# A change to a kernel

A Trainium2 kernel in raw Bass. Each change is traced through the code before it is run; then its result is given, and at the end why.

## The kernel

This version passes the check below. Parts that the changes do not touch are left out, as marked.

~~~python
from contextlib import ExitStack
import concourse.bass as bass
from concourse import mybir
F32 = mybir.dt.float32
F32R = mybir.dt.float32r
I32 = mybir.dt.int32
ALU = mybir.AluOpType
ACT = mybir.ActivationFunctionType
AX = mybir.AxisListType.X
P = 128
NEG = -1e30
SLOPE = 0.2
EPS = 1e-5
def at_least(eng, sem, value):
    if not isinstance(value, int) or value > 0:
        eng.wait_ge(sem, value)
def pause(eng, sem, value, own):
    if not isinstance(value, int) or value > 0:
        eng.wait_ge(sem, value)
        eng.sem_inc(own, 1)
class Steps:
    def __init__(self, eng, sem, per):
        self.eng, self.sem, self.per, self.base, self.k = eng, sem, per, 0, 0
    def unit(self, n):
        assert self.k in (0, self.per), self.k
        self.base, self.k = n * self.per, 0
    def done(self, instruction):
        self.k += 1
        instruction.then_inc(self.sem, 1)
    def wait(self):
        self.eng.wait_ge(self.sem, self.base + self.k)
def graph_net(nc, x, adj, w_proj, w_att, b_att, attn_w, attn_b, w1, b1, w2, b2, g1, beta1, g2, beta2, out):
    B, N, D = x.shape
    H, K2 = w_att.shape
    HK = K2 // 2
    L, _, F = w1.shape
    NT = B * N // P
    GPT = P // N
    KD = D // P
    CF = F // P
# ... lines 41 to 46 left out
    WC = D + 2 * H
    HC = HK + 1
    RING = 2
# ... lines 50 to 52 left out
    res_d = nc.dram_tensor("first_block_out", (P, NT, D), F32, kind="Internal").ap()
    act_d = nc.dram_tensor("second_block_in", (P, NT, D), F32, kind="Internal").ap()
# ... lines 55 to 57 left out
    with ctx:
        def sb(name, shape, dt=F32, where=None):
            return (where or ctx).enter_context(nc.sbuf_tensor(name, shape, dt))
        def sem(name):
            return ctx.enter_context(nc.semaphore(name))
        bank = [ctx.enter_context(nc.psum_tensor(f"bank{i}", [P, 512], F32)) for i in range(8)]
        ident = sb("ident", [P, P])
        node_of = sb("node_of", [P, N])
        same_graph = sb("same_graph", [P, P])
        minus_half = sb("minus_half", [P, TG])
        w1_hi, w1_lo = (sb(n, [P, L, KD, F], F32R) for n in ("w1_hi", "w1_lo"))
        w2_hi, w2_lo = (sb(n, [P, L, CF, D], F32R) for n in ("w2_hi", "w2_lo"))
        b1_col = sb("b1_col", [P, L, CF])
        g1_row, c1_row, g2_row, beta2_row = (sb(n, [P, L, D]) for n in ("g1_row", "c1_row", "g2_row", "beta2_row"))
        att_row = sb("att_row", [P, L, 2, D])
# ... lines 73 to 75 left out
        wcat_hi, wcat_lo = (sb(n, [P, KD, WC], F32R, where=projection) for n in ("wcat_hi", "wcat_lo"))
        batt_row = sb("batt_row", [P, H], where=projection)
        with setup:
            stage = sb("stage", [P, 2, KD * F], where=setup)
            wcat = sb("wcat", [P, KD, WC], where=setup)
            watt_row = sb("watt_row", [P, 2, H, HK], where=setup)
            prod = sb("prod", [P, H, HK], where=setup)
            b1_raw = sb("b1_raw", [P, L, CF], where=setup)
            g1_col, beta1_col = (sb(n, [P, L, KD], where=setup) for n in ("g1_col", "beta1_col"))
            b2_row = sb("b2_row", [P, L, D], where=setup)
            s_w = [sem(f"stage_loaded{i}") for i in range(2)]
            s_col, s_rows, s_cat = sem("columns_loaded"), sem("rows_loaded"), sem("wcat_loaded")
            s_fill, s_const = sem("consts_filled"), sem("consts_made")
            s_bias, s_scaled = sem("bias_products"), sem("weights_scaled")
            s_hi, s_lo, s_su = sem("weight_hi"), sem("weight_lo"), sem("setup_vector")
            s_b1, s_same = sem("bias_kept"), sem("same_graph_made")
# ... lines 92 to 94 left out
            def _(sp):
                with nc.allow_non_contiguous_dma(reason="small columns"):
                    for k in range(KD):
                        sp.dma_start(wcat[:, k, 0:D], w_proj[k * P:(k + 1) * P, :]).then_inc(s_cat, 16)
                    for i in range(2):
                        sp.dma_start(watt_row[:, i], w_att[:, i * HK:(i + 1) * HK].rearrange("(a h) k -> a h k", a=1)
                                     .broadcast_to([P, H, HK])).then_inc(s_cat, 16)
# ... lines 102 to 104 left out
                    for n, (l, which) in enumerate(JOBS):
                        if n >= 2:
                            sp.wait_ge(s_lo, n - 1 + 1)
                        if which == 1:
                            sp.dma_start(stage[:, n % 2, :].rearrange("p (c f) -> p c f", c=KD),
# ... lines 110 to 114 left out
            def _(pool):
                pool.memset(ident[:], 0.0).then_inc(s_fill, 1)
                pool.memset(node_of[:], 0.0).then_inc(s_fill, 1)
                pool.memset(minus_half[:], -0.5).then_inc(s_const, 1)
                pool.wait_ge(s_fill, 2)
                pool.affine_select(out=ident[:], in_=ident[:], compare_op=ALU.not_equal, fill=1.0, base=0,
# ... lines 121 to 126 left out
                with nc.allow_non_contiguous_dma(reason="broadcast rows"):
                    for l in range(L):
                        for dst, src in ((g1_row, g1), (c1_row, beta1), (g2_row, g2), (beta2_row, beta2), (b2_row, b2)):
                            pool.dma_start(dst[:, l, :], row(src[l], D)).then_inc(s_rows, 16)
                        pool.dma_start(att_row[:, l].rearrange("p a d -> p (a d)"), row(attn_w[l], 2 * D)).then_inc(s_rows, 16)
                    pool.dma_start(attb_row[:], row(attn_b, L)).then_inc(s_rows, 16)
                    pool.dma_start(batt_row[:], row(b_att, H)).then_inc(s_rows, 16)
                pool.wait_ge(s_rows, 16 * (6 * L + 2))
                pool.tensor_tensor(c1_row[:], c1_row[:], b2_row[:], ALU.add).then_inc(s_const, 1)
            @blk.tensor
            def _(pe):
                pe.wait_ge(s_col, 48)
                for l in range(L):
                    n = 2 * l
                    pe.wait_ge(s_w[0], 16 * (l + 1))
                    for c in range(CF):
                        for k in range(KD):
                            mm = pe.matmul(bank[0][:, l * CF + c:l * CF + c + 1],
                                           stage[:, n % 2, k * F + c * P:k * F + (c + 1) * P], beta1_col[:, l, k:k + 1],
                                           start=(k == 0), stop=(k == KD - 1))
                    mm.then_inc(s_bias, 1)
            @blk.scalar
            def _(act):
                act.wait_ge(s_su, 2 * KD * 2)
                act.copy(wcat_hi[:], wcat[:]).then_inc(s_hi, 1)
                for n, (l, which) in enumerate(JOBS):
                    if which == 1:
                        act.wait_ge(s_scaled, (l + 1) * KD)
                        act.copy(w1_hi[:, l].rearrange("p c f -> p (c f)"), stage[:, n % 2, :]).then_inc(s_hi, 1)
                    else:
                        act.wait_ge(s_w[1], 16 * (l + 1))
                        act.copy(w2_hi[:, l].rearrange("p c f -> p (c f)"), stage[:, n % 2, :]).then_inc(s_hi, 1)
            @blk.vector
            def _(dve):
                dve.memset(same_graph[:], 0.0).then_inc(s_same, 1)
                dve.wait_ge(s_same, 1)
                for g in range(GPT):
                    dve.memset(same_graph[g * N:(g + 1) * N, g * N:(g + 1) * N], 1.0).then_inc(s_same, 1)
                dve.wait_ge(s_cat, 16 * (KD + 2))
                done = 0
                for k in range(KD):
                    for i in range(2):
                        if done:
                            dve.wait_ge(s_su, done)
                        dve.tensor_tensor(prod[:], wcat[:, k, 0:D].rearrange("p (h k) -> p h k", h=H), watt_row[:, i],
                                          ALU.mult).then_inc(s_su, 1)
                        dve.wait_ge(s_su, done + 1)
                        dve.tensor_reduce(wcat[:, k, D + i * H:D + (i + 1) * H], prod[:], AX, ALU.add).then_inc(s_su, 1)
                        done += 2
                dve.wait_ge(s_hi, 1)
                dve.tensor_tensor(wcat_lo[:], wcat[:], wcat_hi[:].bitcast(F32), ALU.subtract).then_inc(s_lo, 1)
                dve.wait_ge(s_col, 48)
                for n, (l, which) in enumerate(JOBS):
                    if which == 1:
                        dve.wait_ge(s_bias, l + 1)
                        dve.tensor_tensor(b1_col[:, l], bank[0][:, l * CF:(l + 1) * CF], b1_raw[:, l], ALU.add).then_inc(s_b1, 1)
                        for k in range(KD):
                            w = stage[:, n % 2, k * F:(k + 1) * F]
                            dve.tensor_scalar(w, w, g1_col[:, l, k:k + 1], None, ALU.mult).then_inc(s_scaled, 1)
                        dve.wait_ge(s_scaled, (l + 1) * KD)
                        hi, lo = w1_hi, w1_lo
                    else:
                        hi, lo = w2_hi, w2_lo
                    dve.wait_ge(s_hi, n + 2)
                    dve.tensor_tensor(lo[:, l].rearrange("p c f -> p (c f)"), stage[:, n % 2, :],
                                      hi[:, l].rearrange("p c f -> p (c f)").bitcast(F32), ALU.subtract).then_inc(s_lo, 1)
                dve.wait_ge(s_lo, len(JOBS) + 1)
        first = ExitStack()
        with first:
            XR = 16
            xin = sb("xin", [P, XR, D], where=first)
            adjin = sb("adjin", [P, XR, N], I32, where=first)
            hrelu = sb("hrelu", [P, 2, D], where=first)
            hT_hi, hT_lo = (sb(n, [P, 2, D], F32R, where=first) for n in ("hT_hi", "hT_lo"))
            xh = sb("xh", [P, 4, H, HC], where=first)
            a_src = sb("a_src", [P, 4, H], where=first)
            a_dst = sb("a_dst", [P, 4, H], where=first)
            dst_diag = sb("dst_diag", [P, 2, H, N], where=first)
            no_edge = sb("no_edge", [P, N], where=first)
            masked, scored, leaky, shifted = (sb(n, [P, H, N], where=first) for n in ("masked", "scored", "leaky", "shifted"))
            top, top_s, top_l = (sb(n, [P, H], where=first) for n in ("top", "top_s", "top_l"))
            weights = sb("weights", [P, H, P], where=first)
            weights_T = sb("weights_T", [P, 2, H, P], where=first)
            inv = sb("inv", [P, H], where=first)
            headout = sb("headout", [P, D], where=first)
# ... lines 212 to 222 stand in the diff
            q_mv, q_rs, q_nmr, q_h = sem("q_mean_var"), sem("q_rstd"), sem("q_shift"), sem("q_h")
            q_tr, q_hi, q_lo = sem("q_hT"), sem("q_hT_hi"), sem("q_hT_lo")
# ... lines 225 to 233 stand in the diff
                with eng.Fori(HEAD // 4, NT // 4) as i:
                    for t in range(4):
                        step(i * 4 + t, t)
                for tau in range(NT, NT + LAG):
# ... lines 238 to 243 stand in the diff
                    pause(sp, q_ld, 32 * g, q_own_sp)
                    sp.dma_start(xin[:, part * 4:part * 4 + 4, :], x_v[:, bass.ts(g, 4), :]).then_inc(q_ld, 16)
                    sp.dma_start(adjin[:, part * 4:part * 4 + 4, :], adj_v[:, bass.ts(g, 4), :]).then_inc(q_ld, 16)
                def store_group(g, half):
                    pause(sp, q_res, 4 * g + 4, q_own_sp)
                    pause(sp, q_act, 4 * g + 4, q_own_sp)
                    pause(sp, q_st, 32 * g, q_own_sp)
                    sp.dma_start(res_d[:, bass.ts(g, 4), :], x_res[:, half * 4:half * 4 + 4, :]).then_inc(q_st, 16)
                    sp.dma_start(act_d[:, bass.ts(g, 4), :], x_act[:, half * 4:half * 4 + 4, :]).then_inc(q_st, 16)
                for g in range(4):
                    load_group(g, g)
                with sp.Fori(0, NG // 4 - 1) as i:
                    for part in range(4):
                        store_group(i * 4 + part, part % 2)
                        load_group(i * 4 + (part + 4), part)
                for g in range(NG - 4, NG):
                    store_group(g, g % 2)
                sp.wait_ge(q_st, 32 * NG)
            @blk.tensor
            def _(pe):
                def step(tau, t):
                    T, r = tau - 6, (t - 6)
                    if has(T):
                        pe.wait_ge(q_diag, T + 1)
# ... lines 268 to 289 stand in the diff
                        at_least(pe, q_xh, T - 1)
                        at_least(pe, q_asd, 2 * (T - 1))
                        for k in range(KD):
                            for p, (a, w) in enumerate(((hT_hi, wcat_hi), (hT_hi, wcat_lo), (hT_lo, wcat_hi))):
# ... lines 294 to 306 stand in the diff
                def step(tau, t):
                    T, r = tau - 3, (t - 3)
                    if has(T):
# ... lines 310 to 315 stand in the diff
                        at_least(act, q_ag, T - 1)
# ... lines 317 to 335 stand in the diff
                        at_least(act, q_wt, T)
                        if isinstance(T, int) and T == 0:
                            act.wait_ge(q_zero, 1)
# ... lines 339 to 364 stand in the diff
                        at_least(pool, q_d, T)
                        pool.tensor_tensor(scored[:], masked[:], a_src[:, r % 4, :].unsqueeze(2).broadcast_to([P, H, N]),
                                           ALU.add).then_inc(q_sc, 1)
                    T, r = tau - 5, (t - 5)
                    if has(T):
                        pool.wait_ge(q_asd, 2 * T + 2)
                        at_least(pool, q_bc, T - 1)
                        pool.tensor_tensor(dst_diag[:, r % 2], node_of[:].unsqueeze(1).broadcast_to([P, H, N]),
                                           a_dst[:, r % 4, :].unsqueeze(2).broadcast_to([P, H, N]), ALU.mult).then_inc(q_diag, 1)
                steps(pool, step)
            @blk.vector
# ... lines 376 to 463 stand in the diff
        with second:
            x_cur = sb("x_cur", [P, QG, TG, D], where=second)
            x_fin = sb("x_fin", [P, 2, TG, D], where=second)
            adj_raw = sb("adj_raw", [P, QG, TG, N], I32, where=second)
            mask = sb("mask", [P, QG, TG, N], where=second)
            mask_sum = sb("mask_sum", [P, TG, N], where=second)
            dots = sb("dots", [P, D], where=second)
            s_src, s_dst = (sb(n, [P, TG], where=second) for n in ("s_src", "s_dst"))
            src_b = sb("src_b", [P, TG], where=second)
            diag2 = sb("diag2", [P, TG, N], where=second)
            masked2, scored2, leaky2, shifted2 = (sb(n, [P, TG, N], where=second)
                                                  for n in ("masked2", "scored2", "leaky2", "shifted2"))
            top2, top2_s, top2_l = (sb(n, [P, TG], where=second) for n in ("top2", "top2_s", "top2_l"))
            attn = sb("attn", [P, TG, P], where=second)
            attn_T = sb("attn_T", [P, TG, P], where=second)
            row_sum, row_inv = (sb(n, [P, TG], where=second) for n in ("row_sum", "row_inv"))
            n_tok = sb("n_tok", [P, TG, D], where=second)
            nT_hi, nT_lo = (sb(n, [P, 2, KD, TOK], F32R, where=second) for n in ("nT_hi", "nT_lo"))
            base = sb("base", [P, 2, TG, D], where=second)
            hid = sb("hid", [P, RING, TOK], where=second)
            hid_hi, hid_lo = (sb(n, [P, RING, TOK], F32R, where=second) for n in ("hid_hi", "hid_lo"))
            y_tok = sb("y_tok", [P, 2, TG, D], where=second)
            st_a, st_f = (sb(n, [P, TG, 6], where=second) for n in ("st_a", "st_f"))
            mv_a, mv_f = (sb(n, [P, TG, 2], where=second) for n in ("mv_a", "mv_f"))
            ve_a, ve_f, rs_a, rs_f, nm_a, nm_f = (sb(n, [P, TG], where=second)
                                                  for n in ("ve_a", "ve_f", "rs_a", "rs_f", "nm_a", "nm_f"))
            HID, FF = (bank[0], bank[1]), (bank[2], bank[3])
            SPREAD, ATT_T = bank[4], bank[5]
            AGG = NT_B = (bank[6], bank[7])
            s_in = [sem(f"group_loaded{g}") for g in range(QG)]
            s_res = [sem(f"res_loaded{i}") for i in range(2)]
            s_out = [sem(f"group_stored{i}") for i in range(2)]
            s_own, s_own_sp, s_zero, s_scd = sem("vector_paused"), sem("sync_paused"), sem("attn_zeroed"), sem("scores_leaky")
            s_hid, s_gelu, s_split, s_ff = sem("hidden"), sem("gelu"), sem("hidden_split"), sem("ff_chunk")
            s_y = sem("ff_read")
            s_stf, s_mvf, s_rsf, s_nmf, s_yn = sem("y_stats"), sem("y_mean_var"), sem("y_rstd"), sem("y_shift"), sem("y_norm")
            s_x, s_fin = sem("x_new"), sem("out_ready")
            s_dots, s_dg = sem("dots_done"), sem("dst_diagonal")
            s_spread, s_sc, s_sh, s_at = sem("dst_spread"), sem("score_steps"), sem("shifted_ready"), sem("attn_ready")
            s_atT, s_atk, s_agg = sem("attn_T_ready"), sem("attn_T_kept"), sem("aggregated")
            s_inv, s_u, s_sta, s_mva = sem("row_sums"), sem("residual_a"), sem("a_stats"), sem("a_mean_var")
            s_rsa, s_nma, s_n = sem("a_rstd"), sem("a_shift"), sem("n_ready")
            s_nT, s_nhi, s_nlo, s_base = sem("nT"), sem("nT_hi_ready"), sem("nT_lo_ready"), sem("base_ready")
            blk = second.enter_context(nc.Block())
            def laps(eng, before, lap):
                before()
                with eng.Fori(0, LAPS - 1) as i:
                    lap(i, False)
                lap(LAPS - 1, True)
            def layer_group(s):
                return s % SLOTS // QG, s % QG
            @blk.sync
            def _(sp):
# ... lines 517 to 528 left out
                def refill(i, g, last):
                    if not last:
                        pause(sp, s_u, TG * (i * SLOTS + (L - 1) * QG + g + 1), s_own_sp)
                        load(i + 1, g)
                def put_out(i, g, last):
                    n = i * QG + g
                    pause(sp, s_fin, n + 3, s_own_sp)
                    sp.dma_start(out_v[:, bass.ts(n, TG), :], x_fin[:, g % 2]).then_inc(s_out[g % 2], 16)
                    pause(sp, s_out[g % 2], 16 * (i * (QG // 2) + g // 2 + 1), s_own_sp)
                    if g < 2:
                        load_res(i, g + 2)
                    elif not last:
                        load_res(i + 1, g - 2)
                def lap(i, last):
                    for g in range(3):
                        refill(i, g, last)
                    put_out(i, 0, last)
                    refill(i, 3, last)
                    for g in range(1, QG):
                        put_out(i, g, last)
                laps(sp, before, lap)
            @blk.tensor
            def _(pe):
                pe.sem_inc(s_ff, RING)
# ... lines 553 to 556 left out
                def turn_attn(V, s):
                    pe.wait_ge(s_at, GPT * (V + 1))
                    for t in range(TG):
                        mm = pe.transpose(ATT_T[:, t * P:(t + 1) * P], attn[:, t, :], ident[:])
                    mm.then_inc(s_atT, 1)
                def aggregate(V, s):
                    l, g = layer_group(s)
                    pe.wait_ge(s_atk, V + 1)
                    for t in range(TG):
                        mm = pe.matmul(AGG[t // 2][:, (t % 2) * D:(t % 2 + 1) * D], attn_T[:, t, :], x_cur[:, g, t, :],
                                       start=True, stop=True)
                    mm.then_inc(s_agg, 1)
                def turn_n(V, s):
                    for k in range(KD):
                        if k == 0:
                            pe.wait_ge(s_n, TG * (V + 1))
                        for t in range(TG):
                            mm = pe.transpose(NT_B[k][:, t * P:(t + 1) * P], n_tok[:, t, k * P:(k + 1) * P], ident[:])
                        mm.then_inc(s_nT, 1)
                def hidden(U, s, c):
                    l, g = layer_group(s)
                    if c == 0:
                        pe.wait_ge(s_nlo, KD * (U + 1))
                    pe.wait_ge(s_gelu, CF * U + c + 1)
                    for k in range(KD):
                        for p, (w, a) in enumerate(((w1_hi, nT_hi), (w1_hi, nT_lo), (w1_lo, nT_hi))):
                            mm = pe.matmul(HID[c % 2][:], w[:, l, k, c * P:(c + 1) * P], a[:, s % 2, k, :],
                                           start=(k == 0 and p == 0), stop=(k == KD - 1 and p == 2))
                    mm.then_inc(s_hid, 1)
                def output(U, s, c):
# ... lines 587 to 590 left out
                    for t in range(TG):
                        for p, (a, w) in enumerate(((hid_hi, w2_hi), (hid_hi, w2_lo), (hid_lo, w2_hi))):
                            mm = pe.matmul(FF[t // 2][:, (t % 2) * D:(t % 2 + 1) * D], a[:, c % RING, t * P:(t + 1) * P],
                                           w[:, l, c, :], start=(c == 0 and t % 2 == 0 and p == 0),
                                           stop=(c == CF - 1 and p == 2), skip_group_check=True)
                    mm.then_inc(s_ff, 1)
# ... lines 597 to 602 left out
                def lap(i, last):
                    for s in range(SLOTS):
                        U = i * SLOTS + s
                        nxt, nxt2 = not last or s + 1 < SLOTS, not last or s + 2 < SLOTS
# ... lines 607 to 622 left out
            def _(act):
                act.sem_inc(s_gelu, 2)
                def gelu(U, s, c):
# ... lines 626 to 629 left out
                    act.activation(hid_hi[:, c % RING, :], HID[c % 2][:], ACT.Gelu, bias=b1_col[:, l, c:c + 1]).then_inc(s_gelu, 1)
                def norm_y(U, par, ts):
                    for t in ts:
                        act.wait_ge(s_nmf, U + 1)
                        act.activation(y_tok[:, par, t, :], y_tok[:, par, t, :], ACT.Identity, bias=nm_f[:, t:t + 1],
                                       scale=rs_f[:, t:t + 1]).then_inc(s_yn, 1)
# ... lines 636 to 641 left out
                def keep_attn(V, s):
                    act.wait_ge(s_atT, V + 1)
                    at_least(act, s_agg, V)
                    act.copy(attn_T[:].rearrange("p t i -> p (t i)"), ATT_T[:]).then_inc(s_atk, 1)
                def norm_n(V, s):
                    act.wait_ge(s_nma, V + 1)
                    for t in range(TG):
                        act.activation(n_tok[:, t, :], n_tok[:, t, :], ACT.Identity, bias=nm_a[:, t:t + 1],
                                       scale=rs_a[:, t:t + 1]).then_inc(s_n, 1)
                def split_n(V, s):
                    for k in range(KD):
                        act.wait_ge(s_nT, KD * V + k + 1)
                        act.copy(nT_hi[:, s % 2, k, :], NT_B[k][:]).then_inc(s_nhi, 1)
# ... lines 655 to 680 left out
            def _(pool):
                pool.sem_inc(s_fin, 2)
                pool.sem_inc(s_x, 4)
                def rstd_of(dst, src, wait, count, done):
                    pool.wait_ge(wait, count)
                    pool.tensor_tensor(dst[:], src[:], minus_half[:], ALU.pow).then_inc(done, 1)
                def post(i, s, nxt):
# ... lines 688 to 692 left out
                    pool.tensor_tensor(xg, y, g2_row[:, l].unsqueeze(1).broadcast_to([P, TG, D]), ALU.mult).then_inc(s_x, 1)
# ... lines 694 to 696 left out
                    pool.tensor_tensor(xg, xg, beta2_row[:, l].unsqueeze(1).broadcast_to([P, TG, D]), ALU.add).then_inc(s_x, 1)
                    if l == L - 1:
                        pool.wait_ge(s_x, 2 * U + 6)
                        pool.wait_ge(s_res[g % 2], 16 * (i * (QG // 2) + g // 2 + 1))
                        pool.tensor_tensor(x_fin[:, g % 2], x_fin[:, g % 2], y, ALU.add).then_inc(s_fin, 1)
                def make_base(V, s):
                    l, g = layer_group(s)
                    pool.wait_ge(s_n, TG * (V + 1))
                    pool.tensor_tensor(base[:, s % 2], n_tok[:], g1_row[:, l].unsqueeze(1).broadcast_to([P, TG, D]),
                                       ALU.mult).then_inc(s_base, 1)
                    pool.wait_ge(s_base, 2 * V + 1)
                    pool.tensor_tensor(base[:, s % 2], base[:, s % 2], c1_row[:, l].unsqueeze(1).broadcast_to([P, TG, D]),
                                       ALU.add).then_inc(s_base, 1)
# ... lines 710 to 730 left out
            def _(dve):
                dve.memset(attn[:], 0.0).then_inc(s_zero, 1)
                dve.sem_inc(s_y, TG)
                score = Steps(dve, s_sc, 7)
                def split(U, c):
                    dve.wait_ge(s_gelu, CF * U + c + 3)
                    dve.tensor_tensor(hid_lo[:, c % RING, :], hid[:, c % RING, :], hid_hi[:, c % RING, :].bitcast(F32),
                                      ALU.subtract).then_inc(s_split, 1)
                def take_y(i, s):
# ... lines 740 to 747 left out
                    for t in range(TG):
                        dve.tensor_tensor(y_tok[:, s % 2, t, :], FF[t // 2][:, (t % 2) * D:(t % 2 + 1) * D], base[:, s % 2, t, :],
                                          ALU.add).then_inc(s_y, 1)
                def stats_y(U, s):
                    for t in range(TG):
                        dve.wait_ge(s_y, TG * (U + 1) + t + 1)
                        dve.bn_stats(st_f[:, t, :], y_tok[:, s % 2, t, :]).then_inc(s_stf, 1)
                    pause(dve, s_stf, TG * U + TG, s_own)
                    for t in range(TG):
                        dve.bn_aggr(mv_f[:, t, :], st_f[:, t, :]).then_inc(s_mvf, 1)
                    dve.wait_ge(s_mvf, (TG + 1) * U + TG)
                    dve.tensor_scalar(ve_f[:].unsqueeze(2), mv_f[:, :, 1:2], EPS, None, ALU.add).then_inc(s_mvf, 1)
                def shift_y(U, s):
                    dve.wait_ge(s_rsf, U + 1)
                    dve.scalar_tensor_tensor(nm_f[:].unsqueeze(2), mv_f[:, :, 0:1], -1.0, rs_f[:].unsqueeze(2),
                                             ALU.mult, ALU.mult).then_inc(s_nmf, 1)
                def dots_of(i, s, ts):
# ... lines 765 to 771 left out
                    for t in ts:
                        for j, dst in enumerate((s_src, s_dst)):
                            n = 2 * t + j
                            at_least(dve, s_dots, 8 * V + n)
                            dve.tensor_tensor_reduce(dots[:], x_cur[:, g, t, :], att_row[:, l, j, :], 1.0, 0.0,
                                                     ALU.mult, ALU.add, dst[:, t:t + 1]).then_inc(s_dots, 1)
                def diagonal(i, s):
# ... lines 779 to 782 left out
                    dve.tensor_tensor(diag2[:], node_of[:].unsqueeze(1).broadcast_to([P, TG, N]),
                                      s_dst[:].unsqueeze(2).broadcast_to([P, TG, N]), ALU.mult).then_inc(s_dg, 1)
                    score.unit(V)
                    score.done(dve.tensor_scalar(src_b[:], s_src[:], attb_row[:, l:l + 1], None, ALU.add))
                    if l == 0:
                        score.done(dve.tensor_tensor(mask_sum[:], adj_raw[:, g], node_of[:].unsqueeze(1).broadcast_to([P, TG, N]),
                                                     ALU.add))
                        score.wait()
                        score.done(dve.tensor_scalar(mask[:, g], mask_sum[:], 0.0, NEG, ALU.is_le, ALU.mult))
                        score.wait()
                    else:
                        score.k += 2
                        dve.sem_inc(s_sc, 2)
                def scores(i, s):
                    l, g = layer_group(s)
                    V = i * SLOTS + s
                    score.wait()
# ... lines 800 to 802 left out
                    score.wait()
                    score.done(dve.tensor_reduce(top2[:], masked2[:], AX, ALU.max))
                    dve.tensor_tensor(scored2[:], masked2[:], src_b[:].unsqueeze(2).broadcast_to([P, TG, N]),
                                      ALU.add).then_inc(s_scd, 1)
                    score.wait()
                    score.done(dve.tensor_tensor(top2_s[:], top2[:], src_b[:], ALU.add))
                    dve.wait_ge(s_scd, 2 * V + 1)
                    dve.scalar_tensor_tensor(leaky2[:], scored2[:], SLOPE, scored2[:], ALU.mult, ALU.max).then_inc(s_scd, 1)
                    score.wait()
                    score.done(dve.scalar_tensor_tensor(top2_l[:], top2_s[:], SLOPE, top2_s[:], ALU.mult, ALU.max))
                    score.wait()
                    dve.wait_ge(s_scd, 2 * V + 2)
                    at_least(dve, s_at, GPT * V)
                    dve.tensor_tensor(shifted2[:], leaky2[:], top2_l[:].unsqueeze(2).broadcast_to([P, TG, N]),
                                      ALU.subtract).then_inc(s_sh, 1)
                def sums(V):
                    dve.wait_ge(s_at, GPT * (V + 1))
                    dve.tensor_reduce(row_sum[:], attn[:], AX, ALU.add).then_inc(s_inv, 1)
                    dve.wait_ge(s_inv, 2 * V + 1)
                    dve.reciprocal(row_inv[:], row_sum[:]).then_inc(s_inv, 1)
                def residual(i, s):
# ... lines 824 to 829 left out
                    for t in range(TG):
                        dve.scalar_tensor_tensor(n_tok[:, t, :], AGG[t // 2][:, (t % 2) * D:(t % 2 + 1) * D], row_inv[:, t:t + 1],
                                                 x_cur[:, g, t, :], ALU.mult, ALU.add).then_inc(s_u, 1)
                def stats_n(V):
                    for t in range(TG):
                        dve.wait_ge(s_u, TG * V + t + 1)
                        dve.bn_stats(st_a[:, t, :], n_tok[:, t, :]).then_inc(s_sta, 1)
# ... lines 837 to 920 left out
~~~

## The check

Each version is built for the chip and then run in the instruction-level simulator with its race detector on. The run must end, and the outputs must be finite and agree with the reference within bounds. A version can fail by a data race, a semaphore race, a deadlock, NaN or inf, wrong values, a read of memory that it has not written, or a refusal by the build. The simulator fills memory that was never written with NaN and refuses most reads of bytes that still belong to an earlier tile.

## Change 1, to the kernel above

~~~diff
--- before.py
+++ after.py
@@ -212,11 +212,8 @@
             x_res = sb("x_res", [P, 8, D], where=first)
             x_act = sb("x_act", [P, 8, D], where=first)
             stats = sb("stats", [P, 2, 6], where=first)
-            mv = sb("mv", [P, 4, 2], where=first)
-            rstd = sb("rstd", [P, 4, 1], where=first)
-            nmr = sb("nmr", [P, 4, 1], where=first)
-            mv2, rstd2, nmr2 = (sb(n, [P, 4, k], where=first) for n, k in (("mv2", 2), ("rstd2", 1), ("nmr2", 1)))
-            vare, vare2 = (sb(n, [P, 4, 1], where=first) for n in ("vare", "vare2"))
+            mv = sb("mv", [P, 4, 2, 2], where=first)
+            vare, rstd, nmr = (sb(n, [P, 4, 2], where=first) for n in ("vare", "rstd", "nmr"))
             q_own, q_own_sp, q_ld, q_s, q_vs, q_vh = sem("q_paused"), sem("q_sync_paused"), sem("tiles_loaded"), sem("q_stats"), sem("q_score_steps"), sem("q_heads_steps")
             q_st = sem("first_stored")
             q_zero = sem("first_filled")
@@ -225,9 +222,9 @@
             q_xp, q_xh, q_asd, q_diag = sem("q_proj"), sem("q_xh"), sem("q_src_dst"), sem("q_diag")
             q_bc, q_msk, q_sc, q_d, q_e = sem("q_dst_spread"), sem("q_masked"), sem("q_scored"), sem("q_shifted"), sem("q_weights")
             q_wt, q_ev, q_ag = sem("q_weights_T"), sem("q_weights_T_kept"), sem("q_heads")
-            q_res, q_mv2, q_rs2, q_nmr2, q_act = sem("q_res"), sem("q_mean_var2"), sem("q_rstd2"), sem("q_shift2"), sem("q_act")
+            q_res, q_mean, q_act = sem("q_res"), sem("q_mean"), sem("q_act")
             blk = first.enter_context(nc.Block())
-            HEAD, LAG = 16, 10
+            HEAD, LAG = 16, 11
             def steps(eng, step):
                 for tau in range(HEAD):
                     step(tau, tau)
@@ -238,6 +235,8 @@
                     step(tau, tau)
             def has(T):
                 return not isinstance(T, int) or 0 <= T < NT
+            def counted(S):
+                return not isinstance(S, int) or 0 <= S < NT + 9
             @blk.sync
             def _(sp):
                 def load_group(g, part):
@@ -268,22 +267,22 @@
                         at_least(pe, q_msk, T)
                         pe.matmul(bank[4][:], same_graph[:], dst_diag[:, r % 2].rearrange("p h j -> p (h j)"),
                                   start=True, stop=True).then_inc(q_bc, 1)
+                    T, r = tau - 3, (t - 3)
+                    if has(T):
+                        pe.wait_ge(q_h, T + 1)
+                        at_least(pe, q_lo, T - 1)
+                        for k in range(KD):
+                            mm = pe.transpose(bank[r % 2][:, k * P:(k + 1) * P], hrelu[:, r % 2, k * P:(k + 1) * P], ident[:])
+                        mm.then_inc(q_tr, 1)
                     T, r = tau - 8, (t - 8)
                     if has(T):
                         pe.wait_ge(q_ev, 2 * T + 2)
                         pe.wait_ge(q_xh, T + 1)
-                        at_least(pe, q_res, T)
+                        at_least(pe, q_vh, 2 * T)
                         for h in range(H):
                             mm = pe.matmul(bank[7][:, h * HC:(h + 1) * HC], weights_T[:, r % 2, h, :],
                                            xh[:, r % 4, h, :], start=True, stop=True)
                         mm.then_inc(q_ag, 1)
-                    T, r = tau - 7, (t - 7)
-                    if has(T):
-                        pe.wait_ge(q_e, 2 * T + 2)
-                        at_least(pe, q_ev, 2 * T)
-                        for h in range(H):
-                            mm = pe.transpose(bank[5 + h // 4][:, (h % 4) * P:(h % 4 + 1) * P], weights[:, h, :], ident[:])
-                        mm.then_inc(q_wt, 1)
                     T, r = tau - 4, (t - 4)
                     if has(T):
                         pe.wait_ge(q_lo, T + 1)
@@ -294,13 +293,13 @@
                                 mm = pe.matmul(bank[2 + r % 2][:, 0:WC], a[:, r % 2, k * P:(k + 1) * P], w[:, k, :],
                                                start=(k == 0 and p == 0), stop=(k == KD - 1 and p == 2))
                         mm.then_inc(q_xp, 1)
-                    T, r = tau - 3, (t - 3)
-                    if has(T):
-                        pe.wait_ge(q_h, T + 1)
-                        at_least(pe, q_lo, T - 1)
-                        for k in range(KD):
-                            mm = pe.transpose(bank[r % 2][:, k * P:(k + 1) * P], hrelu[:, r % 2, k * P:(k + 1) * P], ident[:])
-                        mm.then_inc(q_tr, 1)
+                    T, r = tau - 7, (t - 7)
+                    if has(T):
+                        pe.wait_ge(q_e, 2 * T + 2)
+                        at_least(pe, q_ev, 2 * T)
+                        for h in range(H):
+                            mm = pe.transpose(bank[5 + h // 4][:, (h % 4) * P:(h % 4 + 1) * P], weights[:, h, :], ident[:])
+                        mm.then_inc(q_wt, 1)
                 steps(pe, step)
             @blk.scalar
             def _(act):
@@ -310,6 +309,19 @@
                         act.wait_ge(q_tr, T + 1)
                         at_least(act, q_xp, T - 1)
                         act.copy(hT_hi[:, r % 2, :], bank[r % 2][:, 0:D]).then_inc(q_hi, 1)
+                    T, r = tau - 2, (t - 2)
+                    if has(T):
+                        act.wait_ge(q_nmr, T + 1)
+                        at_least(act, q_tr, T - 1)
+                        act.activation(hrelu[:, r % 2, :], xin[:, T % XR, :], ACT.Relu,
+                                       bias=nmr[:, r % 4, 0:1], scale=rstd[:, r % 4, 0:1]).then_inc(q_h, 1)
+                    T, r = tau - 4, (t - 4)
+                    if has(T):
+                        act.wait_ge(q_xp, T + 1)
+                        at_least(act, q_ag, T - 3)
+                        if isinstance(T, int) and T == 0:
+                            act.wait_ge(q_zero, 2)
+                        act.copy(xh[:, r % 4, :, 0:HK], bank[2 + r % 2][:, 0:D].rearrange("p (h k) -> p h k", h=H)).then_inc(q_xh, 1)
                     T, r = tau - 7, (t - 7)
                     if has(T):
                         act.wait_ge(q_wt, T + 1)
@@ -317,19 +329,6 @@
                         for b in range(2):
                             act.copy(weights_T[:, r % 2, 4 * b:4 * b + 4, :].rearrange("p h i -> p (h i)"),
                                      bank[5 + b][:]).then_inc(q_ev, 1)
-                    T, r = tau - 2, (t - 2)
-                    if has(T):
-                        act.wait_ge(q_nmr, T + 1)
-                        at_least(act, q_tr, T - 1)
-                        act.activation(hrelu[:, r % 2, :], xin[:, T % XR, :], ACT.Relu,
-                                       bias=nmr[:, r % 4, :], scale=rstd[:, r % 4, :]).then_inc(q_h, 1)
-                    T, r = tau - 4, (t - 4)
-                    if has(T):
-                        act.wait_ge(q_xp, T + 1)
-                        at_least(act, q_ag, T - 3)
-                        if isinstance(T, int) and T == 0:
-                            act.wait_ge(q_zero, 2)
-                        act.copy(xh[:, r % 4, :, 0:HK], bank[2 + r % 2][:, 0:D].rearrange("p (h k) -> p h k", h=H)).then_inc(q_xh, 1)
                     T, r = tau - 6, (t - 6)
                     if has(T):
                         act.wait_ge(q_d, T + 1)
@@ -339,26 +338,22 @@
                         for g in range(GPT):
                             act.activation(weights[g * N:(g + 1) * N, :, g * N:(g + 1) * N],
                                            shifted[g * N:(g + 1) * N], ACT.Exp).then_inc(q_e, 1)
-                    T, r = tau - 10, (t - 10)
-                    if has(T):
-                        act.wait_ge(q_nmr2, T + 1)
+                    T, r = tau - 11, (t - 11)
+                    if has(T):
+                        act.wait_ge(q_nmr, T + 10)
                         if r % 4 == 0:
                             at_least(act, q_st, 8 * (T - 4))
                         act.activation(x_act[:, T % 8, :],
                                        x_res[:, T % 8, :], ACT.Relu,
-                                       bias=nmr2[:, r % 4, :], scale=rstd2[:, r % 4, :]).then_inc(q_act, 1)
+                                       bias=nmr[:, (r + 1) % 4, 1:2], scale=rstd[:, (r + 1) % 4, 1:2]).then_inc(q_act, 1)
                 steps(act, step)
             @blk.gpsimd
             def _(pool):
                 def step(tau, t):
-                    T, r = tau - 1, (t - 1)
-                    if has(T):
-                        pool.wait_ge(q_mv, 2 * T + 2)
-                        pool.tensor_tensor(rstd[:, r % 4, :], vare[:, r % 4, :], minus_half[:, 0:1], ALU.pow).then_inc(q_rs, 1)
-                    T, r = tau - 9, (t - 9)
-                    if has(T):
-                        pool.wait_ge(q_mv2, 2 * T + 2)
-                        pool.tensor_tensor(rstd2[:, r % 4, :], vare2[:, r % 4, :], minus_half[:, 0:1], ALU.pow).then_inc(q_rs2, 1)
+                    S, r = tau - 1, (t - 1)
+                    if counted(S):
+                        pool.wait_ge(q_mv, S + 1)
+                        pool.tensor_tensor(rstd[:, r % 4, :], vare[:, r % 4, :], minus_half[:, 0:2], ALU.pow).then_inc(q_rs, 1)
                     T, r = tau - 6, (t - 6)
                     if has(T):
                         pool.wait_ge(q_msk, T + 1)
@@ -376,88 +371,91 @@
             def _(dve):
                 dve.memset(weights[:], 0.0).then_inc(q_zero, 1)
                 dve.memset(xh[:, :, :, HK:HC], 1.0).then_inc(q_zero, 1)
+                dve.memset(mv[:], 0.0).then_inc(q_zero, 1)
+                dve.wait_ge(q_zero, 3)
                 score = Steps(dve, q_vs, 5)
-                heads = Steps(dve, q_vh, 3)
-                def statistics(tau, t):
-                    T, r = tau - 2, (t - 2)
-                    if has(T):
-                        dve.wait_ge(q_rs, T + 1)
-                        dve.scalar_tensor_tensor(nmr[:, r % 4, :], mv[:, r % 4, 0:1], -1.0, rstd[:, r % 4, :],
-                                                 ALU.mult, ALU.mult).then_inc(q_nmr, 1)
-                    T, r = tau, t
-                    if has(T):
+                heads = Steps(dve, q_vh, 2)
+                def step(tau, t):
+                    scores, r = tau - 6, (t - 6)
+                    if has(scores):
+                        score.unit(scores)
+                        score.done(dve.tensor_scalar(no_edge[:], adjin[:, scores % XR, :], 0.0, NEG, ALU.is_le, ALU.mult))
+                    if has(tau):
                         if t % 4 == 0:
-                            pause(dve, q_ld, 32 * (T // 4 + 1), q_own)
-                        dve.bn_stats(stats[:, 0, :], xin[:, T % XR, :]).then_inc(q_s, 1)
-                        pause(dve, q_s, T + 1, q_own)
-                        dve.bn_aggr(mv[:, r % 4, :], stats[:, 0, :]).then_inc(q_mv, 1)
-                        dve.wait_ge(q_mv, 2 * T + 1)
-                        dve.tensor_scalar(vare[:, r % 4, :], mv[:, r % 4, 1:2], EPS, None, ALU.add).then_inc(q_mv, 1)
-                def step(tau, t):
-                    T, r = tau - 6, (t - 6)
-                    if has(T):
-                        score.unit(T)
-                        score.done(dve.tensor_scalar(no_edge[:], adjin[:, T % XR, :], 0.0, NEG, ALU.is_le, ALU.mult))
+                            pause(dve, q_ld, 32 * (tau // 4 + 1), q_own)
+                        bn = dve.bn_stats(stats[:, 0, :], xin[:, tau % XR, :])
+                    if has(tau - 9):
+                        pause(dve, q_res, tau - 8, q_own)
+                        bn = dve.bn_stats(stats[:, 1, :], x_res[:, (tau - 9) % 8, :])
+                    if counted(tau):
+                        bn.then_inc(q_s, 1)
+                    if has(scores):
                         score.wait()
-                        dve.wait_ge(q_bc, T + 1)
-                        at_least(dve, q_sc, T)
+                        dve.wait_ge(q_bc, scores + 1)
+                        at_least(dve, q_sc, scores)
                         dve.tensor_tensor(masked[:], bank[4][:].rearrange("p (h j) -> p h j", h=H),
                                           no_edge[:].unsqueeze(1).broadcast_to([P, H, N]), ALU.add).then_inc(q_msk, 1)
-                        dve.wait_ge(q_msk, T + 1)
+                    T, r3 = tau - 3, (t - 3)
+                    if has(T):
+                        dve.wait_ge(q_hi, T + 1)
+                        at_least(dve, q_xp, T - 1)
+                        dve.tensor_tensor(hT_lo[:, r3 % 2, :], bank[r3 % 2][:, 0:D], hT_hi[:, r3 % 2, :].bitcast(F32),
+                                          ALU.subtract).then_inc(q_lo, 1)
+                    if has(scores):
+                        dve.wait_ge(q_msk, scores + 1)
                         score.done(dve.tensor_reduce(top[:], masked[:], AX, ALU.max))
-                    statistics(tau, t)
-                    if has(T):
+                    if counted(tau):
+                        pause(dve, q_s, tau + 1, q_own)
+                        for kind, T in ((0, tau), (1, tau - 9)):
+                            if has(T):
+                                last = dve.bn_aggr(mv[:, t % 4, kind, :], stats[:, kind, :])
+                        last.then_inc(q_mean, 1)
+                    if has(scores):
                         score.wait()
                         score.done(dve.tensor_tensor(top_s[:], top[:], a_src[:, r % 4, :], ALU.add))
+                    if counted(tau):
+                        dve.wait_ge(q_mean, tau + 1)
+                        dve.tensor_scalar(vare[:, t % 4].unsqueeze(2), mv[:, t % 4, :, 1:2], EPS, None, ALU.add).then_inc(q_mv, 1)
+                    if has(scores):
                         score.wait()
                         score.done(dve.scalar_tensor_tensor(top_l[:], top_s[:], SLOPE, top_s[:], ALU.mult, ALU.max))
-                        dve.wait_ge(q_sc, T + 1)
+                    S = tau - 2
+                    if counted(S):
+                        dve.wait_ge(q_rs, S + 1)
+                        dve.scalar_tensor_tensor(nmr[:, (t - 2) % 4].unsqueeze(2), mv[:, (t - 2) % 4, :, 0:1], -1.0,
+                                                 rstd[:, (t - 2) % 4].unsqueeze(2), ALU.mult, ALU.mult).then_inc(q_nmr, 1)
+                    if has(scores):
+                        dve.wait_ge(q_sc, scores + 1)
                         score.done(dve.scalar_tensor_tensor(leaky[:], scored[:], SLOPE, scored[:], ALU.mult, ALU.max))
+                    T8 = tau - 8
+                    if has(T8):
+                        heads.unit(T8)
+                        dve.wait_ge(q_ag, T8 + 1)
+                        G = bank[7][:, 0:H * HC].rearrange("p (h k) -> p h k", h=H)
+                        heads.done(dve.reciprocal(inv[:].unsqueeze(2), G[:, :, HK:HC]))
+                    if has(scores):
                         score.wait()
-                        at_least(dve, q_e, 2 * T)
+                        at_least(dve, q_e, 2 * scores)
                         dve.tensor_tensor(shifted[:], leaky[:], top_l[:].unsqueeze(2).broadcast_to([P, H, N]),
                                           ALU.subtract).then_inc(q_d, 1)
-                    T, r = tau - 10, (t - 10)
-                    if has(T):
-                        dve.wait_ge(q_rs2, T + 1)
-                        dve.scalar_tensor_tensor(nmr2[:, r % 4, :], mv2[:, r % 4, 0:1], -1.0, rstd2[:, r % 4, :],
-                                                 ALU.mult, ALU.mult).then_inc(q_nmr2, 1)
-                    T, r = tau - 8, (t - 8)
-                    if has(T):
-                        heads.unit(T)
-                        dve.wait_ge(q_ag, T + 1)
-                        G = bank[7][:, 0:H * HC].rearrange("p (h k) -> p h k", h=H)
-                        heads.done(dve.reciprocal(inv[:].unsqueeze(2), G[:, :, HK:HC]))
+                    if has(T8):
                         heads.wait()
                         heads.done(dve.scalar_tensor_tensor(headout[:].rearrange("p (h k) -> p h k", h=H), G[:, :, 0:HK],
                                                             0.0, inv[:].unsqueeze(2).broadcast_to([P, H, HK]),
                                                             ALU.max, ALU.mult))
-                        heads.wait()
-                        if r % 4 == 0:
-                            at_least(dve, q_st, 8 * (T - 4))
-                        xr = x_res[:, T % 8, :]
-                        dve.tensor_tensor(xr, headout[:], xin[:, T % XR, :], ALU.add).then_inc(q_res, 1)
-                        pause(dve, q_res, T + 1, q_own)
-                        heads.done(dve.bn_stats(stats[:, 1, :], xr))
-                        heads.wait()
-                        dve.sem_inc(q_own, 1)
-                        dve.bn_aggr(mv2[:, r % 4, :], stats[:, 1, :]).then_inc(q_mv2, 1)
-                        dve.wait_ge(q_mv2, 2 * T + 1)
-                        dve.tensor_scalar(vare2[:, r % 4, :], mv2[:, r % 4, 1:2], EPS, None, ALU.add).then_inc(q_mv2, 1)
-                    T, r = tau - 4, (t - 4)
+                    T, r4 = tau - 4, (t - 4)
                     if has(T):
                         dve.wait_ge(q_xh, T + 1)
                         at_least(dve, q_sc, T - 3)
                         at_least(dve, q_diag, T - 3)
-                        X = bank[2 + r % 2]
-                        dve.tensor_tensor(a_src[:, r % 4, :], X[:, D:D + H], batt_row[:], ALU.add).then_inc(q_asd, 1)
-                        dve.tensor_copy(a_dst[:, r % 4, :], X[:, D + H:D + 2 * H]).then_inc(q_asd, 1)
-                    T, r = tau - 3, (t - 3)
-                    if has(T):
-                        dve.wait_ge(q_hi, T + 1)
-                        at_least(dve, q_xp, T - 1)
-                        dve.tensor_tensor(hT_lo[:, r % 2, :], bank[r % 2][:, 0:D], hT_hi[:, r % 2, :].bitcast(F32),
-                                          ALU.subtract).then_inc(q_lo, 1)
+                        X = bank[2 + r4 % 2]
+                        dve.tensor_tensor(a_src[:, r4 % 4, :], X[:, D:D + H], batt_row[:], ALU.add).then_inc(q_asd, 1)
+                        dve.tensor_copy(a_dst[:, r4 % 4, :], X[:, D + H:D + 2 * H]).then_inc(q_asd, 1)
+                    if has(T8):
+                        heads.wait()
+                        if (t - 8) % 4 == 0:
+                            at_least(dve, q_st, 8 * (T8 - 4))
+                        dve.tensor_tensor(x_res[:, T8 % 8, :], headout[:], xin[:, T8 % XR, :], ALU.add).then_inc(q_res, 1)
                 steps(dve, step)
         projection.close()
         second = ExitStack()
~~~

### Trace

1. Hunks, in order.
 - SBUF: `mv` becomes [P,4,2,2]; `vare, rstd, nmr` become [P,4,2]. The separate second-norm buffers go.
 - Semaphores: `q_mv2, q_rs2, q_nmr2` go and `q_mean` comes. `LAG` goes from 10 to 11. `counted(S)` is 0 <= S < NT+9.
 - PE: blocks are reordered; the bank 7 guard becomes `q_vh` at 2T instead of `q_res` at T.
 - ACT: relu (tau-2) and the `xh` copy (tau-4) move ahead of the `weights_T` copy (tau-7). The second relu moves from tau-10 to tau-11.
 - Pool: one `pow` per step over two columns.
 - DVE: one merged step; `heads` goes from 3 to 2; `mv` is zeroed.

2. Do the index maps agree? Statistics of step S hold tile S in column 0 and tile S-9 in column 1, in slot S%4. The first relu of T uses slot T%4 after `act.wait_ge(q_nmr, T + 1)`. The second relu of T needs S=T+9: count T+10, slot (T+9)%4=(T+1)%4. The code has `T + 10` and `(r + 1) % 4`. Last trip: tau=NT+10, T=NT-1, S=NT+8, the last counted one. These maps agree.

3. Is anything read unwritten? In steps 0 to 8 column 1 of `mv` has no aggregate, but `dve.memset(mv[:], 0.0)` with `wait_ge(q_zero, 3)` supplies zeros, and EPS keeps the power finite. In steps NT to NT+8 column 0 is stale but finite. The `q_zero` waits of ACT (1 and 2) still name the first two memsets in DVE order. Closed.

4. Operands: `minus_half[:, 0:2]` lies in [P,TG]; the bank 6/7 split `AGG[t // 2]` shows TG above 2. The Pool op touches SBUF only. `vare[:, t % 4].unsqueeze(2)` and `mv[..., 1:2]` are both [P,2,1]. Legal.

5. Do the counters fit? Score: no_edge, top, top_s, top_l, leaky make 5. Heads: reciprocal and headout make 2. `q_s`, `q_mean`, `q_mv`, `q_rs`, `q_nmr` each rise by one per counted step, and the waits ask S+1. At tau=9 both `bn_stats` run, and the second carries the increment; the Trainium skill calls the VectorE queue strict FIFO, which makes the count cover the first in issue order. `bn_aggr` is alike.

6. Deadlock? At step tau PE transposes tau-3 on `q_h` from ACT step tau-1; ACT copies `hT_hi`, DVE passes `q_hi`, then makes `nmr` of tau-2, on which ACT's relu waits. The `pow` of tau-1 follows DVE step tau-1. `q_ag` of tau-8 needs `q_ev` from ACT step tau-1. Bank 7 waits `q_vh` 2T, which is headout of T-1 on DVE step tau-1. A load of group g+4 follows store g, which needs ACT step 4g+14, while DVE first needs it at 4g+16. No cycle.

7. `x_res`: written at the end of DVE step T+8, read by `bn_stats` at T+9 after `pause(dve, q_res, tau - 8, q_own)`, read by ACT at T+11. The slot is rewritten for T+8 behind `q_st`, whose store waited on `q_act`. Ordered.

8. Slot reuse of `rstd`: Pool writes S into slot S%4, which held S-4. Its last reader is ACT's second relu of T=S-13, at the end of ACT step S-2. Does anything make Pool's write follow that read? Pool waits only `pool.wait_ge(q_mv, S + 1)`, so the order must arrive through DVE at `vare` of step S. It must carry something ACT did in step S-1 or later.

9. Middle trip: before `vare` of step S, DVE passes `dve.wait_ge(q_hi, T + 1)` with T=S-3. ACT does that copy at the start of its step S, after relu 2 of step S-2. In the steady loop the slot is safe. At S=NT+3 and NT+4 `hT_lo` no longer runs, but DVE step S-1 waited `q_xh` for T=S-5, an ACT step S-1 copy. Safe up to S=NT+4.

10. Tail, S=NT+5 (tile T=NT-8 in the second relu, ACT step NT+3). DVE step NT+4 has no `xh` wait for tile NT. Remaining ACT links before `vare` of step NT+5:
 - `q_e` 2*scores in step NT+4, scores=NT-2: the weights of NT-3, ACT step NT+3, issued before the second relu of that step.
 - `q_ag` in step NT+4 for T8=NT-4: through `q_ev`, the `weights_T` copies of NT-4, ACT step NT+3, again before the relu.
 - `q_bc` in step NT+5 for tile NT-1: PE's preceding work is step NT+4, whose `q_e` wait is for NT-3, again ACT step NT+3.
 - `q_st` at the end of step NT+4, when T8%4==0: T8=NT-4, covering tiles up to T8-5=NT-9, one short of NT-8.
 Pool's own waits, `q_msk` and `q_d`, come from DVE.

11. So nothing orders Pool's write of `rstd[:, (NT+5) % 4, :]` after ACT's read `scale=rstd[:, (r + 1) % 4, 1:2]` for tile NT-8. The same holds for S=NT+6 to NT+8 against tiles NT-7 to NT-5: the links that tie ACT to DVE only thin out. Pool writes both columns, so the bytes overlap.

12. Did the old layout order it? There the `vare2` of T came after `q_ag` T+1 in the same step, which reached ACT step T+7, while the reader of T-4 sat in ACT step T+6. The new lag puts that reader in ACT step T+7, after the copies, and so removes the cover.

13. `nmr` slots: DVE writes S at step S+2, with the same reader in ACT step S-2. For S=NT+5 the `q_e` wait of step NT+5 covers it; for NT+6 and NT+7 the `q_ag` wait of step S does. For S=NT+8 the last `q_ag` wait is in step NT+7, reaching only ACT step NT+6 before its relu. That write is also unordered against tile NT-5.

14. Other reuse: `vare` is rewritten after `q_rs`; `hrelu` after `q_tr`; `a_src` after `q_sc`. Banks 0 to 3 keep their `q_lo`, `q_xp`, `q_xh` and `q_asd` guards. These close.

15. Forecast: values, counters and progress look right. The first fault met should be the unordered `rstd` reuse in the drain steps from NT+5, between GpSimd's write and ScalarE's read, with the `nmr` case behind it. Timing may often put the read first, so a detector that judged only actual overlap might stay silent; one that follows semaphore order should report a data race.

Verdict before the run: it fails with a data race (chance of passing: 25 in 100).

### Result

The version failed with a data race.

~~~text
RaceCondition: Single-core race (core 0)
WRITE(rstd) without proper synchronization with prior op READ(rstd) which is Activation instruction #502, but this WRITE is only synchronized with Activation instructions through #501.
Prior Instruction I-1690 : ACT Activation wait:S[first_stored]>=416 out=[dt.float32@x_act_set:[[2048, 128], [1, 256]]] in=[dt.float32@x_res_set:[[2048, 128], [1, 256]], dt.float32@nmr_set+3:[[8, 128], [1, 1]], dt.float32@rstd_set+3:[[8, 128], [1, 1]], 0] func=ActivationFunctionType.Relu  update:S[q_act]++1
Current Instruction I-1937 :  PL TensorTensor wait:S[q_mean_var]>=70 out=[dt.float32@rstd_set+2:[[8, 128], [1, 2]]] in=[dt.float32@vare_set+2:[[8, 128], [1, 2]], dt.float32@minus_half_set:[[4, 128], [1, 2]]] op=AluOpType.pow  update:S[q_rstd]++1
~~~

## Trying a fix

Step 10 found it. Waiting `q_mean_var` 70 makes S=69; ACT #502 waiting `first_stored` 416 makes T=56, so NT=64, S=NT+5, both in slot 1. Pool needs `q_act` S-12 before `pow`; through `q_rs` that also covers step 13's `nmr`.

~~~diff
--- before.py
+++ after.py
@@ -354,4 +354,5 @@
                     if counted(S):
                         pool.wait_ge(q_mv, S + 1)
+                        at_least(pool, q_act, S - 12)
                         pool.tensor_tensor(rstd[:, r % 4, :], vare[:, r % 4, :], minus_half[:, 0:2], ALU.pow).then_inc(q_rs, 1)
                     T, r = tau - 6, (t - 6)
~~~

The second relu of tile S-13 raises `q_act` to S-12, after the first relu of S-4 in ACT's queue, so both readers of the slot precede `pow`. DVE's `nmr` write then follows through `q_rs`. Pool at step S+1 waits for ACT step S-2, which needs only earlier Pool steps, so no cycle appears. All `q_act` increments come from ACT in order. The remaining risk is a later drain fault that the stop concealed; the other reuse guards name their readers directly. Chance of passing: 88 in 100.

The patched version passed the check.

The patch cures the fault: the pass confirms the order in the simulator, and the patched version was not run on a chip. The added wait is redundant up to S=NT+4 and gives the missing order in the drain from S=NT+5 on. "both readers of the slot" is false: DVE's `nmr` also reads `rstd`, covered by `q_mv`. "the other reuse guards name their readers directly" is false too: `nmr` relies on `q_rs`. `NT` is not printed: 64 is the one multiple of four, as the loop in `steps` needs, for which step 69 is counted (`NT` above 60) and lies past the cover of step 9 (`NT` at most 64).

## Why change 1 failed

The Trainium skill's big-picture page decides it: engines run independently and order only through semaphores. Before the change, the `q_ag` wait ahead of `vare2` reached past the slot's reader. A chip has no order here either, though the relu's own store wait is met by then: DVE step 68 passes `q_st` at 448 before this write, so only a late ScalarE would read the new scale (not run).

The trace in hindsight. Steps 8 to 11 decided it, and the run met the fault at the first slot that step 10 named. Step 8 is false in a detail: it asks for something ACT did in step S-1 or later, but the relu's own `q_act`, in step S-2, is enough, as the patched version shows. Step 10 allows for it in its `q_st` link, so the finding stands.

Step 10 lists `q_msk` and `q_d` as Pool's own waits and leaves out `q_asd`, from DVE, and `at_least(pool, q_bc, T - 1)`, from PE. Step 8 is therefore also false where it says that the order must arrive through DVE, but neither of these waits reaches later ACT work than the listed links. The `nmr` case of step 13 was not met in a run; the code of the patched version closes it, since DVE waits `q_rs` S+1, which follows Pool's `q_act` wait.

The pass supports steps 2 to 6 in the simulator. Step 5's unmarked first `bn_stats` and `bn_aggr` rest on more than queue order: the Trainium skill's VectorE page says queue order alone does not make a same-engine read-after-write safe, and here DVE waits for the second op's increment, on `q_s` and on `q_mean`, before the op that reads.

To carry over. When a consumer is moved later, recheck what orders the next write of its slot after that read, and do so in the drain steps too, where waits that gave the order in the steady loop have stopped.
